# A change to a kernel

A Trainium2 kernel in raw Bass. Each change is traced through the code before it is run; then its result is given, and at the end why.

## The inputs

From the reference program:

~~~python
kernel_name = 'mk_macaron_d1_jaxref_r8_d6fcc6'
~~~

The reference program's inputs, by name, type and shape:

~~~text
L0_attn_x: float32 [32, 256, 128]
L0_attn_Wq: float32 [128, 128]
L0_attn_bq: float32 [128]
L0_attn_Wk: float32 [128, 128]
L0_attn_bk: float32 [128]
L0_attn_Wv: float32 [128, 128]
L0_attn_bv: float32 [128]
L0_attn_Wo: float32 [128, 128]
L0_attn_bo: float32 [128]
L0_attn_phase_modulators: float32 [16, 16]
L0_attn_interference_weights: float32 [16]
L0_ffn_cn_w1: float32 [128, 128]
L0_ffn_cn_b1: float32 [128]
L0_ffn_cn_w2: float32 [128, 64]
L0_ffn_cn_b2: float32 [64]
L0_ffn_cn_w3: float32 [64, 32]
L0_ffn_cn_b3: float32 [32]
L0_ffn_cn_w4: float32 [32, 1]
L0_ffn_cn_b4: float32 [1]
L0_ffn_gc_w1: float32 [128, 64]
L0_ffn_gc_b1: float32 [64]
L0_ffn_gc_w2: float32 [64, 32]
L0_ffn_gc_b2: float32 [32]
L0_ffn_gc_w3: float32 [32, 1]
L0_ffn_gc_b3: float32 [1]
L0_ffn_adaptive_range: float32 [1]
~~~

## The kernel

This version passes the check below. Parts that the changes do not touch are left out, as marked.

~~~python
from contextlib import ExitStack
import numpy as np
import concourse.bass as bass
from concourse import mybir
ALU = mybir.AluOpType
ACT = mybir.ActivationFunctionType
AX = mybir.AxisListType
F32 = mybir.dt.float32
I32 = mybir.dt.int32
U32 = mybir.dt.uint32
P = 128
BATCH, SEQ = 32, 256
TOKENS = BATCH * SEQ
TILES = TOKENS // P
HEADS, HD, WL = 16, 8, 16
GROUPS, HPG = 4, 4
STRIP = 32
QUADS, BPQ = BATCH // 4, 4
QTOK = BPQ * SEQ
BANK = 512
SCALE = 1.0 / np.sqrt(HD)
KERR = 2.7e-18 * 1000000.0
LN_EPS = 1e-5
CYCLES = 3
EXACT_ONE_BOUND = 2.4e-4 / KERR
ROW_NORM2 = 129.0
_WIDTHS = [
# ... lines 28 to 33 left out
_EARLY_WIDTHS = [("wq", P), ("wk", P), ("bq", P), ("bk", P), ("iw", WL), ("pm", HEADS * WL)]
def _columns(widths):
    table, at = {}, 0
    for name, width in widths:
        table[name] = (at, width)
        at += width
    return table, at
COL, PARAM_COLS = _columns(_WIDTHS)
EARLY, EARLY_COLS = _columns(_EARLY_WIDTHS)
GQ, GK, GV, GBV, GKB, GQB = 0, P, 2 * P, 2 * P + STRIP, 2 * P + 2 * STRIP, 2 * P + 2 * STRIP + HPG
GKA = GQB + 1
GCOLS = GKA + 1
def col(params, name, k=0, n=None):
    a, w = COL[name] if name in COL else EARLY[name]
    return params[:, a + k:a + k + (w if n is None else n)]
class Store:
    pass
class Load:
    def __init__(self, nc, ctx, s, x_in, params_in, early_in):
        def sem(name):
            return ctx.enter_context(nc.semaphore(name))
# ... lines 55 to 57 left out
        early = ctx.enter_context(nc.sbuf_tensor("early", [P, EARLY_COLS], F32))
        scratch = ctx.enter_context(nc.sbuf_tensor("guard_scratch", [P, 5 * P], F32))
        angle = ctx.enter_context(nc.sbuf_tensor("guard_angle", [P, 3, HEADS * WL], F32))
        turns = ctx.enter_context(nc.sbuf_tensor("guard_turns", [P, HEADS * WL], I32))
        tops = ctx.enter_context(nc.sbuf_tensor("guard_tops", [P, 4], F32))
        psum = ctx.enter_context(nc.psum_tensor("guard_psum", [P, BANK], F32))
        x_tiles = x_in.rearrange("b (u p) f -> p (b u) f", p=P)
        def sync(sp):
            sp.dma_start(early[:], early_in).then_inc(early_loaded, 16)
            for c in range(s.x_chunks):
                n = TILES // s.x_chunks
                if c == 1:
                    sp.dma_start(s.params[:], params_in).then_inc(params_loaded, 16)
                sp.dma_start(s.x[:, c * n:(c + 1) * n, :], x_tiles[:, c * n:(c + 1) * n, :]).then_inc(s.x_loaded[c], 16)
        def vector(dve):
            nc.vector.memset(scratch[:, 0:P], 1.0).then_inc(ones_set, 1)
# ... lines 74 to 121 left out
        def tensor(pe):
            pe.wait_ge(ones_set, 2)
            pe.wait_ge(squares_ready, 1)
            nc.tensor.matmul(psum[:, 0:2 * P], scratch[:, 0:P], scratch[:, P:3 * P], start=True,
                             stop=True).then_inc(sums_ready, 1)
        def scalar(act):
            act.wait_ge(angle_ready, 1)
            nc.scalar.activation(angle[:, 1, :], angle[:, 0, :], ACT.Sin).then_inc(sine_ready, 1)
            act.wait_ge(sine_ready, 1)
        def vector_late(dve):
            dve.wait_ge(params_loaded, 16)
            ar = col(s.params, "arange")
            nc.vector.tensor_scalar(s.ffn_consts[:, 0:1], ar, 0.3, None, ALU.mult).then_inc(step, 1)
            nc.vector.tensor_scalar(s.ffn_consts[:, 1:2], ar, 0.7, None, ALU.mult).then_inc(step, 1)
            nc.vector.tensor_scalar(s.ffn_consts[:, 2:3], col(s.params, "b4"), 0.5, None, ALU.mult).then_inc(step, 1)
            nc.vector.tensor_scalar(s.ffn_consts[:, 3:4], col(s.params, "gb3"), 0.5, None, ALU.mult).then_inc(step, 1)
            dve.wait_ge(step, 18)
        self.params_loaded = params_loaded
        self.sync, self.vector, self.tensor, self.scalar, self.vector_late = sync, vector, tensor, scalar, vector_late
ST = 16
STEPS = CYCLES * TILES // ST
NORM_GROUPS = TILES // 8
class Norm:
    def __init__(self, nc, ctx, s, tag, psum, bank, keep=None):
        def sem(name):
            return ctx.enter_context(nc.semaphore(f"{name}_{tag}"))
        def sb(name, shape):
            return ctx.enter_context(nc.sbuf_tensor(f"{name}_{tag}", shape, F32))
# ... lines 150 to 163 left out
    def moments_of(self, dve, g):
        nc = self.nc
        if g:
            dve.wait_ge(self.moments_ready, 8 * g)
        for k in range(8):
            nc.vector.bn_stats(self.stats[:, k, :], self.s.x[:, 8 * g + k, :]).then_inc(self.stats_ready, 1)
        for k in range(8):
            dve.wait_ge(self.stats_ready, 8 * g + k + 1)
            nc.vector.bn_aggr(self.moments[:, 8 * g + k, :], self.stats[:, k, :]).then_inc(self.moments_ready, 1)
    def root(self, act, g):
        act.wait_ge(self.moments_ready, 8 * g + 8)
        self.nc.scalar.activation(self.std[:, 8 * g:8 * g + 8], self.moments[:, 8 * g:8 * g + 8, 1], ACT.Sqrt,
                                  bias=self.s.eps[:]).then_inc(self.std_ready, 1)
    def scalars(self, dve, g):
# ... lines 178 to 184 left out
        if self.dve_tiles:
            self.await_scalars(dve, g)
            for k in self.dve_tiles:
                ins = self.nc.vector.tensor_scalar(*self.tile(g, k), ALU.mult, ALU.add)
            ins.then_inc(self.dve_normed, 1)
    def await_scalars(self, eng, g):
        eng.wait_ge(self.scalars_ready, g + 1)
        if g >= self.held:
            eng.wait_ge(self.turned_ready, g - 1)
    def tile(self, g, k):
        t = 8 * g + k
        return (self.normed[:, 8 * (g % self.held) + k, :], self.s.x[:, t, :], self.rstd[:, t:t + 1],
                self.shift[:, t:t + 1])
    def normalise_pool(self, pool, g):
        self.await_scalars(pool, g)
        for k in self.pool_tiles:
            ins = self.nc.gpsimd.tensor_scalar(*self.tile(g, k), ALU.mult, ALU.add)
        ins.then_inc(self.pool_normed, 1)
    def normalise_act(self, act, g):
        self.await_scalars(act, g)
        for k in self.act_tiles:
            dst, rows, rstd, shift = self.tile(g, k)
            ins = self.nc.scalar.activation(dst, rows, ACT.Identity, bias=shift, scale=rstd)
        ins.then_inc(self.act_normed, 1)
    def turn(self, pe, g):
        pe.wait_ge(self.pool_normed, g + 1)
        pe.wait_ge(self.act_normed, g + 1)
        if self.dve_tiles:
            pe.wait_ge(self.dve_normed, g + 1)
        if g >= 2:
            pe.wait_ge(self.ft_ready, g - 1)
        for k in range(8):
            b = self.bank + 2 * (g % 2) + k // 4
            ins = self.nc.tensor.transpose(self.psum[:, b, (k % 4) * P:(k % 4 + 1) * P],
                                           self.normed[:, 8 * (g % self.held) + k, :], col(self.s.params, "ident"))
        ins.then_inc(self.turned_ready, 1)
# ... lines 221 to 233 left out
def norm_phase(nc, s, tag, normed, inputs=None):
    with ExitStack() as ctx:
        psum = ctx.enter_context(nc.psum_tensor(f"ln_psum_{tag}", [P, 4, BANK], F32))
# ... lines 237 to 239 left out
        if load:
            @block.sync
            def _(sp):
                load.sync(sp)
        @block.vector
        def _(dve):
            if load:
                load.vector(dve)
            for g in range(NORM_GROUPS + 1):
                if g < NORM_GROUPS:
                    if load:
                        dve.wait_ge(s.x_loaded[g * s.x_chunks // NORM_GROUPS], 16)
                    norm.moments_of(dve, g)
                if g:
                    norm.scalars(dve, g - 1)
            if load:
                load.vector_late(dve)
        @block.scalar
        def _(act):
            if load:
                load.scalar(act)
            for g in range(NORM_GROUPS + 2):
                if g < NORM_GROUPS:
                    norm.root(act, g)
                if 1 <= g <= NORM_GROUPS:
                    norm.normalise_act(act, g - 1)
                if g >= 2:
                    norm.put(act, g - 2, s.row_sums)
            act.wait_ge(norm.ft_ready, NORM_GROUPS)
        @block.gpsimd
        def _(pool):
            for g in range(NORM_GROUPS):
                norm.normalise_pool(pool, g)
        @block.tensor
        def _(pe):
            if load:
                load.tensor(pe)
                pe.wait_ge(load.params_loaded, 16)
            for g in range(NORM_GROUPS):
                norm.turn(pe, g)
def ffn_phase(nc, s, tag, normed, out):
    with ExitStack() as ctx:
        def sem(name):
            return ctx.enter_context(nc.semaphore(f"{name}_{tag}"))
        def sb(name, shape):
            return ctx.enter_context(nc.sbuf_tensor(f"{name}_{tag}", shape, F32))
# ... lines 286 to 299 left out
        psum = ctx.enter_context(nc.psum_tensor(f"ffn_psum_{tag}", [P, 8, BANK], F32))
# ... lines 301 to 304 left out
        def fresh_tiles(u):
            return bass.ds((u % 2) * ST, ST)
        def h2_of(u, c, n):
            return bass.ds((u % 2) * 2 + c, n)
        def chunk_cols(t, c, n=1):
            return bass.ds((t % 4) * (4 * BANK) + c * BANK, n * BANK)
        def iterations(eng, body, context_layer=None):
            for t in range(4):
                body(t, 0, t, False, t % 2)
                if context_layer is not None and t < 3:
                    context_layer(t)
            for t in range(4, 8):
                body(t, 0, 3, True, t % 2)
            with eng.Fori(4, STEPS // 2) as k:
                for odd in range(2):
                    body(k * 2 + odd, 0, 3, True, odd)
            for t in range(STEPS, STEPS + 3):
                body(t, t - STEPS + 1, 3, False, t % 2)
        @block.tensor
        def _(pe):
            def context_layer(k):
                if k:
                    pe.wait_ge(g_act, k)
                w, rows, hidden = (("gw1", P, s.row_sums), ("gw2", 64, g1), ("gw3", STRIP, g2))[k]
                nc.tensor.matmul(psum[0:(64, STRIP, P)[k], TURN + k % 2, 0:BATCH], col(p, w)[0:rows, :],
                                 hidden[0:rows, :], start=True, stop=True).then_inc(g_mm, 1)
            def turn(t, half, odd):
                if half == 0:
                    pe.wait_ge(rows_ready, t - 3)
                if not isinstance(t, int) or t > 4 or half:
                    pe.wait_ge(ft_ready, (t - 4) * 2 + half)
                for k in range(8):
                    ins = nc.tensor.transpose(psum[:, TURN + k // 4, (k % 4) * P:(k % 4 + 1) * P],
                                              fresh[:, odd * ST + half * 8 + k, :], col(p, "ident"))
                ins.then_inc(turned_ready, 1)
# ... lines 340 to 374 left out
            def layer1(t, half, turns):
                if turns:
                    pe.wait_ge(ft_ready, (t - 4) * 2 + half + 1)
                for c in (2 * half, 2 * half + 1):
                    ins = nc.tensor.matmul(psum[:, L1 + c % 2, :], col(p, "w1"), s.ft[:, chunk_cols(t, c)],
                                           start=True, stop=True)
                ins.then_inc(l1_ready, 1)
# ... lines 382 to 386 left out
        def _(act):
            def context_layer(k):
                act.wait_ge(g_mm, k + 1)
                dst, rows, func, bias, scale = (
                    (g1, 64, ACT.Gelu, col(p, "gb1"), 1.0 / SEQ),
                    (g2, STRIP, ACT.Gelu, col(p, "gb2"), 1.0),
                    (gt, P, ACT.Tanh, s.ffn_consts[:, 3:4], 0.5))[k]
                nc.scalar.activation(dst[0:rows, :], psum[0:rows, TURN + k % 2, 0:BATCH], func, bias=bias[0:rows, :],
                                     scale=scale).then_inc(g_act, 1)
            def put(t, half):
                act.wait_ge(turned_ready, (t - 4) * 2 + half + 1)
                nc.scalar.copy(s.ft[:, chunk_cols(t, 2 * half, 2)],
                               psum[:, TURN:TURN + 2, :].rearrange("p a q -> p (a q)")).then_inc(ft_ready, 1)
            def body(t, lo, hi, turns, odd):
                if hi >= 3:
                    u = t - 3
                    act.wait_ge(l4_ready, u + 1)
                    if not isinstance(t, int) or u >= 4:
                        act.wait_ge(coef_ready, u - 3)
                    nc.scalar.activation(th[:, bass.ds((u % 4) * ST, ST)], psum[:, L4, 0:ST], ACT.Tanh, bias=s.ffn_consts[:, 2:3],
                                         scale=0.5).then_inc(tanh_ready, 1)
                if turns:
                    put(t, 0)
                if lo <= 1 <= hi:
                    act.wait_ge(l2_ready, t)
                    nc.scalar.activation(h2[:, h2_of(t - 1, 0, 2), :], psum[:, L2:L2 + 2, :], ACT.Gelu,
                                         bias=col(p, "b2")).then_inc(h2_ready, 1)
                if turns:
                    put(t, 1)
                if lo <= 0:
                    hidden1(t, 0)
                if lo <= 2 <= hi:
                    act.wait_ge(l3_ready, t - 1)
                    nc.scalar.activation(h3[:], psum[:, L3, :], ACT.Gelu, bias=col(p, "b3")).then_inc(h3_ready, 1)
                if lo <= 0:
                    hidden1(t, 1)
            def hidden1(t, half):
                act.wait_ge(l1_ready, t * 2 + half + 1)
                nc.scalar.activation(h1[:, 2 * half:2 * half + 2, :], psum[:, L1:L1 + 2, :], ACT.Gelu,
                                     bias=col(p, "b1")).then_inc(h1_ready, 1)
            iterations(act, body, context_layer)
            if norm:
                for g in range(NORM_GROUPS + 2):
                    if g < NORM_GROUPS:
                        norm.root(act, g)
                    if 1 <= g <= NORM_GROUPS:
                        norm.normalise_act(act, g - 1)
                    if g >= 2:
                        norm.put(act, g - 2)
                act.wait_ge(norm.ft_ready, NORM_GROUPS)
        @block.gpsimd
        def _(pool):
            with pool.Fori(0, STEPS - 4) as u:
                pool.wait_ge(rows_ready, u + 1)
                nc.gpsimd.tensor_copy(normed[:, bass.ds((u % 4) * ST, ST), :],
                                      fresh[:, fresh_tiles(u), :]).then_inc(rows_kept, 1)
            if norm:
                for g in range(NORM_GROUPS):
                    norm.normalise_pool(pool, g)
        @block.vector
        def _(dve):
# ... lines 448 to 465 left out
            TWIST = ((0, 2, ALU.add), (1, 3, ALU.subtract), (2, 0, ALU.subtract), (3, 1, ALU.add))
            def cycle(u, first):
                product(u, first)
                if not (isinstance(u, int) and u < 2):
                    dve.wait_ge(rows_kept, u - 1)
                    dve.wait_ge(turned_ready, (u - 1) * 2)
                for dst, src, op in TWIST:
                    ins = nc.vector.tensor_tensor(fresh[:, fresh_tiles(u), dst * STRIP:(dst + 1) * STRIP],
                                                  normed[:, bass.ds((u % 4) * ST, ST), dst * STRIP:(dst + 1) * STRIP],
                                                  prod[:, :, src * STRIP:(src + 1) * STRIP], op)
                ins.then_inc(rows_ready, 1)
# ... lines 477 to 486 left out
            def last_cycle(u, k):
                dve.wait_ge(rows_kept, u - 3)
                xs = s.x[:, k * ST:(k + 1) * ST, :]
                product(u, False)
                dve.wait_ge(half_added, k + 1)
                for dst, src, op in TWIST:
                    part = xs[:, :, dst * STRIP:(dst + 1) * STRIP]
                    ins = nc.vector.scalar_tensor_tensor(out=part, in0=prod[:, :, src * STRIP:(src + 1) * STRIP],
                                                         scalar=(0.5 if op == ALU.add else -0.5), in1=part,
                                                         op0=ALU.mult, op1=ALU.add)
                ins.then_inc(x_ready, 1)
# ... lines 498 to 509 left out
        @block.sync
        def _(sp):
            if out is None:
                sp.wait_ge(x_ready, 4)
            else:
                out_tiles = out.rearrange("b (u p) f -> p (b u) f", p=P)
                for k in range(4):
                    sp.wait_ge(x_ready, k + 1)
                    sp.dma_start(out_tiles[:, k * ST:(k + 1) * ST, :], s.x[:, k * ST:(k + 1) * ST, :]).then_inc(stored, 16)
                sp.wait_ge(stored, 16 * 4)
BODIES = QUADS * GROUPS
PAIRS, HPP = 2, 2
PAIR_CELLS = HPP * WL // 2
CELLS = PAIRS * PAIR_CELLS
V1 = HD + 1
OFFLOADED = (6, 14, 18, 26, 30)
PASSES_IN = (
# ... lines 527 to 535 left out
PASS_COUNT = 6
ACT_BODY = 2 * CELLS - len(OFFLOADED)
VEC_SLOT = 4
EXP_TOP = 64 * 2 ** 23
MANTISSA, ONE_BITS, EXPONENT = 0x007FFFFF, 0x3F800000, 0x7F800000
QE, QW, QM, QQ = 37.6797618, 1.54356314, -1.70058876, 14.9355406
def units_through(c):
    return 2 * (c + 1) - sum(1 for at in OFFLOADED if at <= c)
TURNS = [c for c in range(CELLS) for _ in range(1 if c in OFFLOADED else 2)]
assert GROUPS * len(TURNS) % 4 == 0
def slot_of(turn, phase):
    return (phase * len(TURNS) + turn) % 4
def slots_of(c, phase):
    return [slot_of(n, phase) for n, at in enumerate(TURNS) if at == c]
AT = (("st1", (1, 1, 2, 3)), ("k", (4,)), ("q", (5,)), ("turn", (7,)), ("v", (8,)), ("wo", (9,)),
      ("nat", (10, 11, 12, 12, 16, 17, 20, 20)), ("peak", (22,)), ("st0", (24, 24, 28, 28)))
AT_FIRST = (("natx", (0, 0, 1, 1)), ("peakx", (2, 2)), ("st1", (3, 3, 4, 4)), ("k", (5,)), ("q", (6,)), ("v", (8,))) + AT[6:]
def plan_of(first, last):
    plan = [[] for _ in range(CELLS)]
    for kind, cells in AT_FIRST if first else AT:
        for n, c in enumerate(cells):
# ... lines 557 to 568 left out
            elif kind in ("k", "q", "v", "peak") and not last:
                plan[c].append((kind, 0))
    return plan
PROLOGUE = ([("k", 0), ("q", 0)] + [("nat", (0, b)) for b in range(BPQ)] + [("peak", 0)] +
            [("st", (0, b)) for b in range(BPQ)] + [("v", 0)])
BURSTS_FIRST = sum(len(c) for c in plan_of(True, False))
BURSTS = sum(len(c) for c in plan_of(False, False))
assert len(PROLOGUE) % 2 == 0 and BURSTS_FIRST % 2 == 0 and BURSTS % 2 == 0
def place(kind, k, first, last):
    return [x for c in plan_of(first, last) for x in c].index((kind, k))
def bursts_before(i):
    if isinstance(i, int) and i == 0:
        return len(PROLOGUE)
    return (i - 1) * BURSTS + (len(PROLOGUE) + BURSTS_FIRST)
def attention_phase(nc, s):
    with ExitStack() as ctx:
        def sem(name):
            return ctx.enter_context(nc.semaphore(name))
        def sb(name, shape, dt=F32):
            return ctx.enter_context(nc.sbuf_tensor(name, shape, dt))
        staged, work_ready, work_used = sem("staged"), sem("work_ready"), sem("work_used")
        exp_done, vec_exp_done, cell_done = sem("exp_done"), sem("vec_exp_done"), sem("cell_done")
        pass_done, pv_used, v_ready = sem("pass_done"), sem("pv_used"), sem("v_ready")
        zeros_set, sums_ready, fold_step, folded = sem("zeros_set"), sem("z_ready"), sem("fold_step"), sem("folded")
        wo_staged, part_ready = sem("wo_staged"), sem("part_ready")
        rows = sb("rows", [P, QTOK])
        gp = sb("gp", [P, GCOLS])
        wo_now = sb("wo_now", [STRIP + 1, P])
        km = sb("km", [P, BPQ, SEQ])
        qs = sb("qs", [P, BPQ, SEQ])
        v_next = sb("v_next", [P, BPQ, 2, HPG, STRIP])
        v_now = sb("v_now", [P, BPQ, 2, HPG, STRIP])
        peak = sb("peak", [P, BPQ, 2, P])
        st = sb("st", [P, PAIRS, HPP, BPQ, BANK])
        v_const = sb("v_const", [P, BPQ, 2, PAIRS, STRIP])
        ex = sb("ex", [P, VEC_SLOT + 1, BPQ, 2, SEQ])
        bits = sb("bits", [P, BPQ * BANK], U32)
        frac = sb("frac", [P, BPQ * BANK], U32)
        turned = sb("turned", [P, WL // 2, 8, STRIP])
        sums = sb("sums", [P, WL // 2, 8, HPP])
        gain = sb("gain", [P, WL // 2, 8, HPP])
# ... lines 610 to 613 left out
        psum = ctx.enter_context(nc.psum_tensor("att_psum", [P, 8, BANK], F32))
        PV = 4
        block = ctx.enter_context(nc.Block())
        p = s.params
        def body_loop(body):
            for n in range(BODIES):
                body(n, n == 0, n == BODIES - 1, n % GROUPS)
        def taken(eng):
            return eng.If(eng.value_load(s.cos_is_one[0:1, 0:1], min_val=0, max_val=1) == 1)
        def zero(x):
            return isinstance(x, int) and x <= 0
        @block.gpsimd
        def _(pool):
            with taken(pool):
                nc.gpsimd.memset(peak[:], 0.0).then_inc(zeros_set, 1)
                nc.gpsimd.memset(v_next[:], 0.0).then_inc(zeros_set, 1)
                pool.wait_ge(zeros_set, 2)
                nc.gpsimd.memset(att_t[STRIP:STRIP + 1], 1.0 / GROUPS).then_inc(zeros_set, 1)
                pool.wait_ge(zeros_set, 3)
                for j in range(HPG):
                    at = (j % HPP) * V1 + HD
                    nc.gpsimd.memset(v_next[:, :, :, j, at:at + 1], 1.0).then_inc(zeros_set, 1)
        @block.sync
        def _(sp):
            with taken(sp):
                def stage(i, used):
                    if used is not None:
                        sp.wait_ge(work_used, used)
                    sp.dma_start(gp[:], s.groups_in[:, bass.ds((i % GROUPS) * GCOLS, GCOLS)]).then_inc(staged, 16)
                    sp.dma_start(rows[:], s.ft[:, bass.ds((i // GROUPS) * QTOK, QTOK)]).then_inc(staged, 16)
                stage(0, None)
                stage(1, PROLOGUE.index(("v", 0)) + 1)
                stage(2, bursts_before(0) + place("v", 0, True, False) + 1)
                with sp.Fori(1, BODIES - 2) as i:
                    stage(i + 2, bursts_before(i) + (place("v", 0, False, False) + 1))
        @block.scalar
        def _(act):
            with taken(act):
                scale = act.alloc_register("channel_scale")
                nc.scalar.activation(table_call[:], s.eps[:], ACT.Exp)
                def body(i, first, last, phase):
                    for turn, c in enumerate(TURNS):
                        pair, within = c // PAIR_CELLS, c % PAIR_CELLS
                        slot = slot_of(turn, phase)
                        k = sorted(slots_of(c, phase)).index(slot)
                        w = 2 * (within // HPP) + k
                        act.reg_load(scale, s.chan_scale[0:1, bass.ds(
                            phase * (HPG * WL) + (pair * HPP + c % HPP) * WL + w, 1)].bitcast(I32))
                        if turn == 0:
                            act.wait_ge(work_used, PROLOGUE.index(("st", (0, BPQ - 1))) + 1 if first else bursts_before(i))
                        elif within == 0 and TURNS[turn - 1] != c:
                            act.wait_ge(work_used, bursts_before(i) + (place("st", (1, BPQ - 1), first, last) + 1))
                        read = TURNS[turn - 4]
                        if turn >= 4:
                            act.wait_ge(cell_done, i * CELLS + (read + 1))
                        elif not first:
                            act.wait_ge(cell_done, (i - 1) * CELLS + (read + 1))
                        nc.scalar.activation(ex[:, slot].rearrange("p b k q -> p (b k q)"),
                                             st[:, pair, c % HPP].rearrange("p b q -> p (b q)"), ACT.Exp,
                                             scale=scale).then_inc(exp_done, 1)
                body_loop(body)
        @block.tensor
        def _(pe):
            with taken(pe):
                def burst(kind, k, n, slot, i, first, last):
                    if not isinstance(n, int) or n >= 2:
                        pe.wait_ge(work_used, n - 1)
                    n0 = bursts_before(i) if not zero(i + 1) else 0
                    def at(kind, k):
                        return PROLOGUE.index((kind, k)) if zero(i + 1) else place(kind, k, first, last)
                    if kind in ("k", "q"):
                        if kind == "k":
# ... lines 686 to 695 left out
                    elif kind in ("nat", "natx"):
                        h, b = k
                        if k == (0, 0):
                            pe.wait_ge(work_used, n0 + (at("q", 0) + 1))
                        for qc in range(2):
                            for jj in range(HPP):
# ... lines 702 to 705 left out
                    elif kind == "peak":
                        pe.wait_ge(work_used, n)
                        for t in range(8):
                            ins = nc.tensor.transpose(psum[:, slot + t // 4, (t % 4) * P:(t % 4 + 1) * P],
                                                      peak[:, t // 2, t % 2, :], col(p, "ident"))
                    elif kind == "peakx":
                        if k == 0:
                            pe.wait_ge(work_used, n)
                        for t in range(4):
                            ins = nc.tensor.transpose(psum[:, slot, t * P:(t + 1) * P], peak[:, 2 * k + t // 2, t % 2, :],
                                                      col(p, "ident"))
                    elif kind == "st":
                        h, b = k
                        if k == (0, 0) or (first and k == (1, 0)):
                            pe.wait_ge(work_used, n)
                        for kc in range(2):
                            for jj in range(HPP):
                                strip = slice((h * HPP + jj) * STRIP, (h * HPP + jj + 1) * STRIP)
                                ins = nc.tensor.matmul(psum[:, slot + jj, kc * SEQ:(kc + 1) * SEQ],
                                                       km[strip, b, kc * P:(kc + 1) * P], qs[strip, b, :],
                                                       start=(kc == 0), stop=(kc == 1), skip_group_check=True)
                    elif kind == "turn":
                        pe.wait_ge(folded, i * 4)
# ... lines 729 to 731 left out
                    elif kind == "wo":
                        pe.wait_ge(work_used, n if last else n0 + (at("turn", 0) + 1))
                        pe.wait_ge(wo_staged, i)
                        for t in range(8):
                            ins = nc.tensor.matmul(psum[:, slot + t // 4, (t % 4) * P:(t % 4 + 1) * P],
                                                   att_t[:, t // 2, (t % 2) * P:(t % 2 + 1) * P], wo_now[:],
                                                   start=(t % 4 == 0), stop=(t % 4 == 3), skip_group_check=True)
                    ins.then_inc(work_ready, 1)
                def pv(i, c, phase):
                    h, jj, within = c // PAIR_CELLS, c % HPP, c % PAIR_CELLS
                    pe.wait_ge(exp_done, i * ACT_BODY + units_through(c))
                    slots = sorted(slots_of(c, phase))
                    if c in OFFLOADED:
                        order = OFFLOADED.index(c)
                        pe.wait_ge(vec_exp_done, i * len(OFFLOADED) + (order + 1))
                        slots.append(VEC_SLOT)
                    group = i * WL + c // HPP
                    if jj == 0 and not (isinstance(i, int) and group < 4):
                        pe.wait_ge(pv_used, group - 3)
                    if within == 0:
                        pe.wait_ge(v_ready, (i * PAIRS + h) * 2 + 2)
                    bank = PV + (c // HPP) % 4
                    for kc in range(2):
                        for b in range(BPQ):
                            ins = nc.tensor.matmul(psum[STRIP * b:STRIP * (b + 1), bank, :],
                                                   v_now[:, b, kc, h * HPP + jj, :],
                                                   ex[:, slots[0]:slots[1] + 1:slots[1] - slots[0], b, kc, :],
                                                   start=(jj == 0 and kc == 0), stop=(jj == 1 and kc == 1))
                    if c in OFFLOADED:
                        power = (bits, frac)[order % 2][:].bitcast(F32).rearrange("p (b k q) -> p b k q", b=BPQ, k=2)
                        for kc in range(2):
                            for b in range(BPQ):
                                ins = nc.tensor.matmul(psum[STRIP * b:STRIP * (b + 1), bank, SEQ:2 * SEQ],
                                                       v_const[:, b, kc, h, :], power[:, b, kc, :],
                                                       start=False, stop=False, skip_group_check=True)
                    ins.then_inc(cell_done, 1)
                for n, (kind, k) in enumerate(PROLOGUE):
                    burst(kind, k, n, 2 * (n % 2), -1, False, False)
                def body(i, first, last, phase):
                    n0, u = bursts_before(i), 0
                    for c, bursts in enumerate(plan_of(first, last)):
                        for kind, k in bursts:
                            burst(kind, k, n0 + u, 2 * (u % 2), i, first, last)
                            u += 1
                        pv(i, c, phase)
                body_loop(body)
                n0 = bursts_before(BODIES - 1) + 6
                for u, kind in enumerate(("turn", "wo")):
                    burst(kind, 0, n0 + u, 2 * (u % 2), BODIES, False, True)
        @block.vector
        def _(dve):
            with taken(dve):
                def evacuate(kind, k, n, slot, i, first, last):
                    dve.wait_ge(work_ready, n + 1)
                    banks = psum[:, slot:slot + 2, :]
                    n0 = bursts_before(i) if not zero(i + 1) else 0
                    def at(kind, k):
                        return PROLOGUE.index((kind, k)) if zero(i + 1) else place(kind, k, first, last)
                    if kind == "k":
                        dve.wait_ge(staged, (i + 1) * 32 + 32)
                        ins = nc.vector.tensor_scalar(km[:].rearrange("p b q -> p (b q)"),
                                                      banks.rearrange("p a q -> p (a q)"), gp[:, GKA:GKA + 1], None, ALU.add)
                    elif kind == "q":
                        ins = nc.vector.tensor_scalar(qs[:].rearrange("p b q -> p (b q)"),
                                                      banks.rearrange("p a q -> p (a q)"), gp[:, GQB:GQB + 1], None, ALU.add)
                    elif kind == "v":
                        src = psum[:, slot, 0:2 * P].rearrange("p (t h j d) -> p t h j d", t=8, h=PAIRS, j=HPP)
                        bias = gp[:, GBV:GBV + STRIP].rearrange("p (o h j d) -> p o h j d", o=1, h=PAIRS, j=HPP)
                        to = v_next[:].rearrange("p b k (h j) s -> p (b k) h j s", j=HPP)
                        for jj in range(HPP):
                            ins = nc.vector.tensor_tensor(to[:, :, :, jj, jj * V1:jj * V1 + HD], src[:, :, :, jj, :],
                                                          bias[:, :, :, jj, :].to_broadcast([P, 8, PAIRS, HD]), ALU.add)
                    elif kind in ("nat", "natx"):
                        h, b = k
                        to = peak[:, b].rearrange("p c (j s) -> p j c s", s=STRIP)[:, h * HPP:(h + 1) * HPP, :, 0]
                        ins = nc.vector.tensor_reduce(to, banks.rearrange("p j (c q) -> p j c q", c=2), AX.X, ALU.max,
                                                      negate=True)
                    elif kind == "peak":
                        dve.wait_ge(work_used, n0 + (at("q", 0) + 1))
                        strips = slice(0, P // 2 if zero(i + 1) else P)
                        all_q = qs[strips].rearrange("p b q -> p (b q)")
                        ins = nc.vector.tensor_tensor(all_q, all_q, psum[strips, slot:slot + 2, :].rearrange("p a q -> p (a q)"),
                                                      ALU.add)
                    elif kind == "peakx":
                        dve.wait_ge(work_used, PROLOGUE.index(("q", 0)) + 1)
                        some_q = qs[P // 2:P, 2 * k:2 * k + 2].rearrange("p b q -> p (b q)")
                        ins = nc.vector.tensor_tensor(some_q, some_q, psum[P // 2:P, slot, :], ALU.add)
                    elif kind == "st":
                        h, b = k
                        if b == 0 and h == 1 and not first:
                            dve.wait_ge(exp_done, i * ACT_BODY)
                        if b == 0 and h == 0 and not zero(i + 1):
                            dve.wait_ge(exp_done, i * ACT_BODY + units_through(PAIR_CELLS - 1))
                        ins = nc.vector.tensor_copy(st[:, h, :, b, :], banks)
                    elif kind == "turn":
# ... lines 827 to 829 left out
                    elif kind == "wo":
                        cols = s.x[:, bass.ds(((i - 1) // GROUPS) * (2 * BPQ), 2 * BPQ), :].rearrange("p t f -> p (t f)")
                        dve.wait_ge(work_used, n - 2)
                        ins = nc.vector.tensor_tensor(cols, cols, banks.rearrange("p a q -> p (a q)"), ALU.add)
                    ins.then_inc(work_used, 1)
                def exp_pass(name, i, order):
                    c = OFFLOADED[order]
                    unit = i * len(OFFLOADED) + order
                    n, h = unit * (PASS_COUNT - 1), c // PAIR_CELLS
                    whole, part_of = (bits, frac) if order % 2 == 0 else (frac, bits)
                    e = ex[:, VEC_SLOT].rearrange("p b k q -> p (b k q)")
# ... lines 841 to 843 left out
                    if name == "I":
                        dve.wait_ge(work_used, bursts_before(i) + (BPQ if h else 0))
                        if not fresh:
                            dve.wait_ge(vec_exp_done, unit)
                            if order == 0 and len(OFFLOADED) % 2 == 1:
                                dve.wait_ge(cell_done, before)
                        w = 2 * ((c % PAIR_CELLS) // HPP) + 1
                        factor = s.chan_bits[:, bass.ds((i % GROUPS) * (HPG * WL) + (h * HPP + c % HPP) * WL + w, 1)]
                        nc.vector.tensor_scalar(whole[:], st[:, h, c % HPP].rearrange("p b q -> p (b q)"), factor,
                                                float(EXP_TOP), ALU.mult, ALU.add).then_inc(pass_done, 1)
                    elif name == "M":
                        dve.wait_ge(pass_done, n + 1)
                        if not fresh:
                            dve.wait_ge(cell_done, before)
                        nc.vector.tensor_scalar(part_of[:], whole[:], MANTISSA, ONE_BITS, ALU.bitwise_and,
                                                ALU.bitwise_or).then_inc(pass_done, 1)
# ... lines 860 to 876 left out
                def transpose_out(i, g):
                    group = i * WL + g
                    dve.wait_ge(cell_done, group * HPP + HPP)
                    if g % 4 == 0 and not zero(group):
                        dve.wait_ge(folded, i * 4 + g // 4)
# ... lines 882 to 893 left out
                def weight(i, half):
                    h = i * 4 + half
                    n = i * 16 + half * 4
                    dve.wait_ge(fold_step, n + 1)
                    nc.vector.tensor_tensor(both, both, gain[:].rearrange("p w c (j o) -> p (w c) j o", o=1)
                                            .to_broadcast([P, 64, HPP, HD]), ALU.mult).then_inc(fold_step, 1)
                def tree(i, half):
# ... lines 901 to 906 left out
                    dve.wait_ge(fold_step, n + 4)
                    to = att[:, :, (half // 2) * 16:(half // 2) * 16 + 16].rearrange("p c (j d) -> p c j d", d=HD)
                    pair = both[:, 0:8], both[:, 8:16]
                    if half % 2 == 0:
                        nc.vector.tensor_tensor(to, *pair, ALU.add).then_inc(folded, 1)
                    else:
                        nc.vector.tensor_tensor(part[:], *pair, ALU.add).then_inc(part_ready, 1)
                        dve.wait_ge(part_ready, i * 2 + (half + 1) // 2)
                        dve.wait_ge(folded, h)
                        nc.vector.tensor_tensor(to, to, part[:], ALU.add).then_inc(folded, 1)
                def stage_wo(i):
                    nc.vector.tensor_copy(wo_now[:], p[0:STRIP + 1, bass.ds(COL["wo"][0] + ((i - 1) % GROUPS) * P, P)]
                                          ).then_inc(wo_staged, 1)
                def stage_v(h, used):
                    dve.wait_ge(work_used, used)
                    nc.vector.tensor_copy(v_now[:, :, :, h * HPP:(h + 1) * HPP, :].rearrange("p b k j s -> p (b k) (j s)"),
                                          v_next[:, :, :, h * HPP:(h + 1) * HPP, :].rearrange("p b k j s -> p (b k) (j s)")
                                          ).then_inc(v_ready, 1)
                    nc.vector.tensor_scalar(v_const[:, :, :, h, :].rearrange("p b k s -> p (b k) s"),
                                            v_next[:, :, :, h * HPP, :].rearrange("p b k s -> p (b k) s"), QE, None,
                                            ALU.mult).then_inc(v_ready, 1)
                for n, (kind, k) in enumerate(PROLOGUE):
                    if (kind, k) == ("nat", (0, 0)):
                        dve.wait_ge(zeros_set, 1)
                    if (kind, k) == ("v", 0):
                        dve.wait_ge(zeros_set, 3 + HPG)
                    evacuate(kind, k, n, 2 * (n % 2), -1, False, False)
                for h in range(PAIRS):
                    stage_v(h, PROLOGUE.index(("v", 0)) + 1)
                def body(i, first, last, phase):
                    n0, u = bursts_before(i), 0
                    for c, bursts in enumerate(plan_of(first, last)):
                        for kind, k in bursts:
# ... lines 940 to 943 left out
                        if c == 6 and not first:
                            dve.wait_ge(cell_done, i * CELLS)
                            stage_v(1, bursts_before(i))
                        if c == 31 and not last:
                            dve.wait_ge(cell_done, i * CELLS + PAIR_CELLS)
                            stage_v(0, n0 + (place("v", 0, first, last) + 1))
                        if c == 3 and not first:
                            weight(i - 1, 3)
# ... lines 952 to 970 left out
                for u, kind in enumerate(("turn", "wo")):
                    evacuate(kind, 0, n0 + u, 2 * (u % 2), BODIES, False, True)
                dve.wait_ge(work_used, n0 + 2)
def attention_general_phase(nc, s):
    with ExitStack() as ctx:
        def sem(name):
            return ctx.enter_context(nc.semaphore(name))
        def sb(name, shape, dt=F32):
            return ctx.enter_context(nc.sbuf_tensor(name, shape, dt))
# ... lines 980 to 996 left out
        psum = ctx.enter_context(nc.psum_tensor("g_psum", [P, 8, BANK], F32))
        KQ, V, QK, PT, OUT, AT, RES = 0, 1, 2, 3, 4, 5, 7
        block = ctx.enter_context(nc.Block())
        p = s.params
        def loops(eng, head, channel, head_end, batch_end):
            flag = eng.value_load(s.cos_is_one[0:1, 0:1], min_val=0, max_val=1)
            with eng.If(flag == 0):
                with eng.Fori(0, BATCH) as b:
                    with eng.Fori(0, HEADS) as h:
                        n = b * HEADS + h
                        head(b, h, n)
                        with eng.Fori(0, WL) as w:
                            channel(h, w, b * (HEADS * WL) + h * WL + w)
                        head_end(b, h, n)
                    batch_end(b)
        def nothing(*_):
            pass
        @block.sync
        def _(sp):
            with sp.If(sp.value_load(s.cos_is_one[0:1, 0:1], min_val=0, max_val=1) == 0):
                sp.dma_start(all_groups[:], s.groups_in).then_inc(g_loaded, 16)
        @block.vector
        def _(dve):
            def done():
                nc.vector.drain()
            def head(b, h, n):
                dve.wait_ge(g_loaded, 16)
                nc.vector.tensor_copy(gp[:], all_groups[:, bass.ds((h // HPG) * GCOLS, GCOLS)]).then_inc(g_staged, 1)
                nc.vector.tensor_copy(rows[:], s.ft[:, bass.ds(b * SEQ, SEQ)]).then_inc(g_staged, 1)
                done()
# ... lines 1027 to 1039 left out
            def channel(h, w, r):
# ... lines 1041 to 1064 left out
                done()
                nc.vector.tensor_reduce(negmax[:], x[:], AX.X, ALU.max, negate=True).then_inc(g_shifted, 1)
                dve.wait_ge(g_exps, r * 2 + 2)
                nc.vector.reciprocal(gain[:, 0, :], total[:])
# ... lines 1069 to 1075 left out
            def head_end(b, h, n):
                dve.wait_ge(g_turned, n + 1)
                nc.vector.tensor_copy(probs[:], psum[:, PT, :].rearrange("p (a q) -> p a q", a=2)).then_inc(g_probs, 1)
                dve.wait_ge(g_heads_out, n + 1)
                nc.vector.tensor_copy(att[:, :, bass.ds(h * HD, HD)],
                                      psum[:, OUT, 0:2 * HD].rearrange("p (a d) -> p a d", a=2)).then_inc(g_head_in, 1)
            def batch_end(b):
                dve.wait_ge(g_att_turned, b + 1)
                for a in range(2):
                    nc.vector.tensor_copy(att_t[:, a], psum[0:STRIP, AT + a, :].rearrange("p (g q) -> p g q", g=GROUPS)
                                          ).then_inc(g_att_in, 1)
                cols = s.x[:, bass.ds(b * 2, 2), :]
                nc.vector.tensor_tensor(cols, cols, col(p, "bo").rearrange("p (o f) -> p o f", o=1)
                                        .to_broadcast([P, 2, P]), ALU.add)
                done()
                dve.wait_ge(g_result, b + 1)
                nc.vector.tensor_tensor(cols, cols, psum[:, RES, 0:2 * P].rearrange("p (a f) -> p a f", a=2),
                                        ALU.add).then_inc(g_added, 1)
            loops(dve, head, channel, head_end, batch_end)
        @block.scalar
        def _(act):
            def channel(h, w, r):
                act.wait_ge(g_angles, r + 1)
                nc.scalar.activation(sine[:], angle[:], ACT.Sin).then_inc(g_sines, 1)
                act.wait_ge(g_shifted, r + 1)
                for a in range(2):
                    nc.scalar.activation(e[:, a, :], x[:, a, :], ACT.Exp, bias=negmax[:, a:a + 1],
                                         accum_out=total[:, a:a + 1]).then_inc(g_exps, 1)
            loops(act, nothing, channel, nothing, nothing)
        @block.tensor
        def _(pe):
            def head(b, h, n):
                pe.wait_ge(g_staged, n * 2 + 2)
                nc.tensor.matmul(psum[:, KQ, 0:SEQ], gp[:, GK:GK + P], rows[:], start=True, stop=False,
                                 skip_group_check=True)
                nc.tensor.matmul(psum[:, KQ, SEQ:2 * SEQ], gp[:, GQ:GQ + P], rows[:], start=False, stop=True,
                                 skip_group_check=True)
                for k in range(2):
                    ins = nc.tensor.matmul(psum[:, V, k * STRIP:(k + 1) * STRIP], rows[:, k * P:(k + 1) * P],
                                           gp[:, GV:GV + STRIP], start=(k == 0), stop=(k == 1), skip_group_check=True)
                ins.then_inc(g_projected, 1)
                pe.wait_ge(g_operands, n * 3 + 3)
                for a in range(2):
                    ins = nc.tensor.matmul(psum[:, QK, a * SEQ:(a + 1) * SEQ], qs[:, a * P:(a + 1) * P], km[:],
                                           start=(a == 0), stop=(a == 1), skip_group_check=True)
                ins.then_inc(g_scores, 1)
            def head_end(b, h, n):
                pe.wait_ge(g_mixed, n * (2 * WL) + 2 * WL)
                for a in range(2):
                    for k in range(2):
                        ins = nc.tensor.transpose(psum[:, PT, k * SEQ + a * P:k * SEQ + (a + 1) * P],
                                                  mix[:, a, k * P:(k + 1) * P], col(p, "ident"))
                ins.then_inc(g_turned, 1)
                pe.wait_ge(g_probs, n + 1)
                for a in range(2):
                    for k in range(2):
                        ins = nc.tensor.matmul(psum[:, OUT, a * HD:(a + 1) * HD], probs[:, k, a * P:(a + 1) * P],
                                               v[:, k, :], start=(a == 0 and k == 0), stop=(k == 1), skip_group_check=True)
                ins.then_inc(g_heads_out, 1)
            def batch_end(b):
                pe.wait_ge(g_head_in, b * HEADS + HEADS)
                for a in range(2):
                    for g in range(GROUPS):
                        ins = nc.tensor.transpose(psum[0:STRIP, AT + a, g * P:(g + 1) * P],
                                                  att[:, a, g * STRIP:(g + 1) * STRIP], col(p, "ident"))
                ins.then_inc(g_att_turned, 1)
                pe.wait_ge(g_att_in, b * 2 + 2)
                for a in range(2):
                    for g in range(GROUPS):
                        ins = nc.tensor.matmul(psum[:, RES, a * P:(a + 1) * P], att_t[:, a, g, :],
                                               col(p, "wo", g * P, P)[0:STRIP, :], start=(a == 0 and g == 0),
                                               stop=(g == GROUPS - 1), skip_group_check=True)
                ins.then_inc(g_result, 1)
                pe.wait_ge(g_added, b + 1)
            loops(pe, head, nothing, head_end, batch_end)
def build(nc, x_in, params_in, early_in, groups_in, out):
    with ExitStack() as ctx:
        def sb(name, shape, dt=F32):
            return ctx.enter_context(nc.sbuf_tensor(name, shape, dt))
        s = Store()
        s.x_chunks = 8
        s.x_loaded = [ctx.enter_context(nc.semaphore(f"x_loaded_{c}")) for c in range(s.x_chunks)]
# ... lines 1158 to 1168 left out
        with nc.sbuf_tensor("normed_a", [P, TILES, P], F32) as normed:
# ... lines 1170 to 1173 left out
        with nc.sbuf_tensor("normed_c", [P, TILES, P], F32) as normed:
            norm_phase(nc, s, "c", normed)
            ffn_phase(nc, s, "c", normed, out)
def strip_columns(w):
    w = np.asarray(w)
    out = np.zeros(w.shape[:-1] + (GROUPS, HPG, STRIP), w.dtype)
    out[..., 1:1 + HD] = w.reshape(w.shape[:-1] + (GROUPS, HPG, HD))
    return out.reshape(w.shape[:-1] + (GROUPS, P))
def lay_out(d):
    f = np.float32
    par, early = np.zeros((P, PARAM_COLS), f), np.zeros((P, EARLY_COLS), f)
    def put(name, value, rows=P):
        array, a = (par, COL[name][0]) if name in COL else (early, EARLY[name][0])
        array[:rows, a:a + value.shape[-1]] = value
# ... lines 1188 to 1217 left out
    par[STRIP, COL["wo"][0]:COL["wo"][0] + GROUPS * P] = np.tile(d["bo"], GROUPS)
# ... lines 1219 to 1231 left out
def kernel(**inputs):
# ... lines 1233 to 1240 left out
    for name, a in (("x", np.ascontiguousarray(d["x"])), ("params", par), ("early", early), ("groups", grp)):
        arrays[f"in_{name}_dram"] = a
        args.append(nc.dram_tensor(f"in_{name}_dram", a.shape, mybir.dt.from_np(a.dtype), kind="ExternalInput").ap())
    args.append(nc.dram_tensor("out_dram", (BATCH, SEQ, P), F32, kind="ExternalOutput").ap())
# ... lines 1245 to 1248 left out
~~~

## The check

Each version is built for the chip and then run in the instruction-level simulator with its race detector on. The run must end, and the outputs must be finite and agree with the reference within bounds. A version can fail by a data race, a semaphore race, a deadlock, NaN or inf, wrong values, a read of memory that it has not written, or a refusal by the build. The simulator fills memory that was never written with NaN and refuses most reads of bytes that still belong to an earlier tile.

## Change 1, to the kernel above

~~~diff
--- before.py
+++ after.py
@@ -591,6 +591,7 @@
         pass_done, pv_used, v_ready = sem("pass_done"), sem("pv_used"), sem("v_ready")
         zeros_set, sums_ready, fold_step, folded = sem("zeros_set"), sem("z_ready"), sem("fold_step"), sem("folded")
         wo_staged, part_ready = sem("wo_staged"), sem("part_ready")
+        v_moved = [sem(f"v_moved_{h}") for h in range(PAIRS)]
         rows = sb("rows", [P, QTOK])
         gp = sb("gp", [P, GCOLS])
         wo_now = sb("wo_now", [STRIP + 1, P])
@@ -641,11 +642,30 @@
                         sp.wait_ge(work_used, used)
                     sp.dma_start(gp[:], s.groups_in[:, bass.ds((i % GROUPS) * GCOLS, GCOLS)]).then_inc(staged, 16)
                     sp.dma_start(rows[:], s.ft[:, bass.ds((i // GROUPS) * QTOK, QTOK)]).then_inc(staged, 16)
+                def move_v(h, used):
+                    sp.wait_ge(work_used, used)
+                    sp.dma_start(v_now[:, :, :, h * HPP:(h + 1) * HPP, :].rearrange("p b k j s -> p (b k) (j s)"),
+                                 v_next[:, :, :, h * HPP:(h + 1) * HPP, :].rearrange("p b k j s -> p (b k) (j s)")
+                                 ).then_inc(v_moved[h], 16)
+                def next_v(i):
+                    return bursts_before(i) + place("v", 0, i == 0, False) + 1
                 stage(0, None)
+                sp.wait_ge(zeros_set, 3 + HPG)
+                for h in range(PAIRS):
+                    move_v(h, PROLOGUE.index(("v", 0)) + 1)
                 stage(1, PROLOGUE.index(("v", 0)) + 1)
-                stage(2, bursts_before(0) + place("v", 0, True, False) + 1)
-                with sp.Fori(1, BODIES - 2) as i:
-                    stage(i + 2, bursts_before(i) + (place("v", 0, False, False) + 1))
+                for i in range(BODIES - 1):
+                    if i:
+                        sp.wait_ge(cell_done, i * CELLS)
+                        move_v(1, bursts_before(i))
+                    if i + 2 < BODIES:
+                        stage(i + 2, next_v(i))
+                    sp.wait_ge(cell_done, i * CELLS + PAIR_CELLS)
+                    move_v(0, next_v(i))
+                sp.wait_ge(cell_done, (BODIES - 1) * CELLS)
+                move_v(1, bursts_before(BODIES - 1))
+                for h in range(PAIRS):
+                    sp.wait_ge(v_moved[h], BODIES * 16)
         @block.scalar
         def _(act):
             with taken(act):
@@ -749,7 +769,8 @@
                     if jj == 0 and not (isinstance(i, int) and group < 4):
                         pe.wait_ge(pv_used, group - 3)
                     if within == 0:
-                        pe.wait_ge(v_ready, (i * PAIRS + h) * 2 + 2)
+                        pe.wait_ge(v_ready, i * PAIRS + h + 1)
+                        pe.wait_ge(v_moved[h], (i + 1) * 16)
                     bank = PV + (c // HPP) % 4
                     for kc in range(2):
                         for b in range(BPQ):
@@ -795,6 +816,9 @@
                         ins = nc.vector.tensor_scalar(qs[:].rearrange("p b q -> p (b q)"),
                                                       banks.rearrange("p a q -> p (a q)"), gp[:, GQB:GQB + 1], None, ALU.add)
                     elif kind == "v":
+                        if not zero(i + 1):
+                            for h in range(PAIRS):
+                                dve.wait_ge(v_moved[h], (i + 1) * 16)
                         src = psum[:, slot, 0:2 * P].rearrange("p (t h j d) -> p t h j d", t=8, h=PAIRS, j=HPP)
                         bias = gp[:, GBV:GBV + STRIP].rearrange("p (o h j d) -> p o h j d", o=1, h=PAIRS, j=HPP)
                         to = v_next[:].rearrange("p b k (h j) s -> p (b k) h j s", j=HPP)
@@ -919,9 +943,6 @@
                                           ).then_inc(wo_staged, 1)
                 def stage_v(h, used):
                     dve.wait_ge(work_used, used)
-                    nc.vector.tensor_copy(v_now[:, :, :, h * HPP:(h + 1) * HPP, :].rearrange("p b k j s -> p (b k) (j s)"),
-                                          v_next[:, :, :, h * HPP:(h + 1) * HPP, :].rearrange("p b k j s -> p (b k) (j s)")
-                                          ).then_inc(v_ready, 1)
                     nc.vector.tensor_scalar(v_const[:, :, :, h, :].rearrange("p b k s -> p (b k) s"),
                                             v_next[:, :, :, h * HPP, :].rearrange("p b k s -> p (b k) s"), QE, None,
                                             ALU.mult).then_inc(v_ready, 1)
~~~

### Trace

1. The hunks, in order.
 - Hunk 1 adds the semaphores `v_moved[0]` and `v_moved[1]`.
 - Hunk 2 (sync): adds `move_v`, a DMA from a half of `v_next` to the same half of `v_now`. It also adds `next_v`, a wait on `zeros_set`, and an unrolled loop in place of `stage(2, ...)` and the `Fori`. New waits use `cell_done` and `work_used`, and the queue ends with waits on `v_moved`.
 - Hunk 3 (`pv`): the `v_ready` count becomes `i * PAIRS + h + 1`, and a wait on `v_moved[h]` is added.
 - Hunk 4 (`evacuate`, "v"): waits on both `v_moved` before writing `v_next`.
 - Hunk 5 (`stage_v`): drops the Vector copy to `v_now` and its `v_ready` increment. The `v_const` write stays.

2. Constants. `BATCH` is 32, so `QUADS` is 8 and `BODIES` is 32. `CELLS` is 2 * 16 = 32 and `PAIR_CELLS` is 16. The prologue has 1+1+4+1+4+1 = 12 bursts, with "v" at index 11, so its wait is `work_used >= 12`.

3. Totals on `v_moved`. Half 0 gets one prologue move plus one for each i in 0..30, which is 32. Half 1 gets one in the prologue, 30 for i = 1..30, and one after the loop, which is also 32. The final wait `BODIES * 16` = 512 matches both totals.

4. Staging. The old code issued stages 0, 1 and 2, then i+2 for i = 1..29, ending at 31. The new code issues `stage(i + 2, ...)` for i = 0..29, also ending at 31. The threshold is `next_v(i)`, where `i == 0` selects the first plan. This gives 12 + place + 1 for i = 0, and the old expression for later i. The counts agree. `staged` still receives 32 per stage, in the same order.

5. `v_ready` counts. The prologue `stage_v` calls bring it to 1 and 2. Body 0 at c == 31 makes 3, and body 1 at c == 6 makes 4. `pv` asks for 1 and 2 in body 0, and 3 and 4 in body 1. In body 31 it asks for 63 and 64. Stages through body 30's c == 31 total 2 + 1 + 30*2 = 63, and c == 6 of body 31 gives 64. The dropped increment is matched by the changed count. No other printed wait names `v_ready`; lines 841 to 843, 940 to 943 and 952 to 970 are left out and are not guessed at.

6. First move: are all bytes of `v_next` written before the DMA reads them? Pool writes zeros (one increment of `zeros_set`) and then four ones columns. The `peak` and `att_t` memsets bring the total to 2 + 1 + 4 = 7. `sp.wait_ge(zeros_set, 3 + HPG)` is 7, reachable only when all have finished. The value columns come from the "v" evacuation: two `tensor_tensor` instructions with the increment on the last. The Trainium skill's page on VectorE says the next op does not start until the pipe empties, though one that is not held starts earlier. It adds that this is not a visibility fence for a following reader. The reader here waits on the second instruction's completion semaphore, and the first instruction is one whole instruction older. `move_v` waits for `work_used >= 12`, so both sources are ordered before the read.

7. Later moves, reading `v_next`. Half 0 for body i+1 waits for `work_used >= next_v(i)`, which counts the evacuation that wrote it. Half 1 for body i+1 is issued in loop trip i+1 after `bursts_before(i + 1)`, later still. Could the next "v" evacuation overwrite a half still being copied? In body 0 it waits for both semaphores at 16, the prologue moves. In body 5 it waits for 96, which is six moves: prologue plus trips 0..4 for half 0, and prologue plus trips 1..5 for half 1. That is exactly the set reading the old contents. Body 31 has no "v". The overwrite is ordered behind the full DMA increments. On the Vector queue itself, `stage_v(1)` at c == 6 reads `v_next` before "v" at c == 8 writes it, and Vector's own wait on `pass_done` for the "M" pass at c == 7, issued after `stage_v(1)`, stands between the two.

8. Later moves, writing `v_now`. Half 0 for body i+1 waits for `cell_done >= i * 32 + 16`. The last reader of half 0 in body i is c = 15, whose increment makes the count i*32 + 16, and its increment sits on the last matmul; the skill says MATMULs start and complete in program order. Half 1 for body i waits for `cell_done >= i * 32`, meaning c = 31 of body i-1 has finished. While half 0 is written, `pv` reads half 1; indices j 0..1 and 2..3 are separate 64-element runs of each 128-element row. Both write-after-read pairs close.

9. New reads by TensorE. `pe.wait_ge(v_moved[h], (i + 1) * 16)` stands at `within == 0`, which is c = 0 and c = 16. Body 0 needs 16 on each. Body 1 c = 0 needs 32 on half 0, sent by trip 0; c = 16 needs 32 on half 1, sent by trip 1. Body 31 c = 16 needs 512, sent by the move after the loop.

10. Can two moves be in flight on one semaphore, so that partial increments mix? The next half 0 move follows `cell_done` for c = 15, which follows TensorE's wait for the full previous count at c = 0. The next half 1 move follows c = 31, behind the wait at c = 16. The Vector waits in "v" are also settled before the next increments, since those moves require `work_used` counts that the evacuation itself makes. So every multiple of 16 belongs to one finished DMA, and separate semaphores keep the halves apart. No mixing is possible.

11. Deadlock over the sync queue order. The prologue moves need Pool's memsets, which wait for nothing outside Pool, and twelve evacuations, which need only stage 0 from the sync queue. Stage 1 then waits for 12 again. Trip 0: stage 2 waits for "v" of body 0 at c = 8; Vector there needs `v_moved` at 16, already issued. The "k" evacuation at c = 5 of body 0 needs `staged >= 64`, from stage 1, also issued. Then `cell_done >= 16` needs TensorE to pass c = 15, which uses half 0 only.

12. Middle trip, i = 5. Sync waits for `cell_done >= 160`, all of body 4. Vector at c == 6 of body 5 waits for the same 160, so this adds no dependency on later work. The move of half 1 needs `work_used >= bursts_before(5)`, met by body 4's bursts. Vector at c = 8 then waits for 96 on half 1; that DMA has no remaining prerequisite. Stage 6, for body 5's "k", was issued in trip 4 before the `cell_done >= 144` wait. Body 6's c = 0 needs the half 0 move of trip 5, whose waits are "v" of body 5 and c = 15 of body 5, both earlier. No cycle.

13. Last trips. Trip 30 skips staging, waits for `cell_done >= 976` and moves half 0 for body 31. Then `cell_done >= 992` permits the last half 1 move. Body 31's c = 16 waits on it. The ending waits hold the sync engine until both halves land, so nothing outlives the buffers.

14. Operand legality. Both sides are SBUF, F32, shape [128, 8, 64], partitions in dim 0, innermost run contiguous at 256 bytes, row step 128 elements. No cast, no accumulate, so the sync queue is allowed. With 128 partitions over 16 engines there are 64 data descriptors per engine, far below 65,535. The skill's DMA page says transfers below 512 B do a read-modify-write. It does not say that neighbouring bytes outside the run are at risk, and the runs are whole 256-byte pieces, so this remains only a small doubt. No SBUF tensor is added, and two semaphores are a small growth.

15. Names in the hunk 4 loop. `for h in range(PAIRS)` sets `h` inside `evacuate`, but the "v" branch reads no `h` afterwards in Python; the rearrange strings use `h=PAIRS`. Harmless.

16. Weighing. No fault was found. The riskiest access is the asynchronous DMA read of `v_next` beside the next "v" evacuation, closed by `dve.wait_ge(v_moved[h], (i + 1) * 16)` for both halves. The next riskiest, the write of `v_now` under running matmuls, closes with `sp.wait_ge(cell_done, i * CELLS + PAIR_CELLS)` and its `i * CELLS` partner. The forecast is a pass, with leftover doubt about the unprinted lines.

Verdict before the run: it passes the check (chance of passing: 90 in 100).

### Result

The version passed the check. It also gave the right result on a Trainium2 chip.

## Why change 1 passed

A near version failed with a semaphore race:

~~~text
SemaphoreRace: PE (I-8195) waits for semaphore $171 v_moved >= 16, which can be met by SP (I-2080) (incremented it to 16) and also by SP (I-2082) (incremented it to 32): on hardware the wait may pass after either.
~~~

From that version to this one:

~~~diff
--- before.py
+++ after.py
@@ -591,5 +591,6 @@
         pass_done, pv_used, v_ready = sem("pass_done"), sem("pv_used"), sem("v_ready")
         zeros_set, sums_ready, fold_step, folded = sem("zeros_set"), sem("z_ready"), sem("fold_step"), sem("folded")
-        wo_staged, part_ready, v_moved = sem("wo_staged"), sem("part_ready"), sem("v_moved")
+        wo_staged, part_ready = sem("wo_staged"), sem("part_ready")
+        v_moved = [sem(f"v_moved_{h}") for h in range(PAIRS)]
         rows = sb("rows", [P, QTOK])
         gp = sb("gp", [P, GCOLS])
@@ -646,5 +647,5 @@
                     sp.dma_start(v_now[:, :, :, h * HPP:(h + 1) * HPP, :].rearrange("p b k j s -> p (b k) (j s)"),
                                  v_next[:, :, :, h * HPP:(h + 1) * HPP, :].rearrange("p b k j s -> p (b k) (j s)")
-                                 ).then_inc(v_moved, 16)
+                                 ).then_inc(v_moved[h], 16)
                 def next_v(i):
                     return bursts_before(i) + place("v", 0, i == 0, False) + 1
@@ -664,5 +665,6 @@
                 sp.wait_ge(cell_done, (BODIES - 1) * CELLS)
                 move_v(1, bursts_before(BODIES - 1))
-                sp.wait_ge(v_moved, BODIES * PAIRS * 16)
+                for h in range(PAIRS):
+                    sp.wait_ge(v_moved[h], BODIES * 16)
         @block.scalar
         def _(act):
@@ -769,5 +771,5 @@
                     if within == 0:
                         pe.wait_ge(v_ready, i * PAIRS + h + 1)
-                        pe.wait_ge(v_moved, (i * PAIRS + h + 1) * 16)
+                        pe.wait_ge(v_moved[h], (i + 1) * 16)
                     bank = PV + (c // HPP) % 4
                     for kc in range(2):
@@ -816,5 +818,6 @@
                     elif kind == "v":
                         if not zero(i + 1):
-                            dve.wait_ge(v_moved, (i + 1) * PAIRS * 16)
+                            for h in range(PAIRS):
+                                dve.wait_ge(v_moved[h], (i + 1) * 16)
                         src = psum[:, slot, 0:2 * P].rearrange("p (t h j d) -> p t h j d", t=8, h=PAIRS, j=HPP)
                         bias = gp[:, GBV:GBV + STRIP].rearrange("p (o h j d) -> p o h j d", o=1, h=PAIRS, j=HPP)
~~~

The copy into `v_now` is now a DMA, and in the prologue both halves are issued back to back after the same `work_used` count. Nothing makes the second wait for the first to land. What keeps this right is one semaphore per half: `.then_inc(v_moved[h], 16)`, with `pe.wait_ge(v_moved[h], (i + 1) * 16)` in `pv`. Before body 0 only one DMA can bring `v_moved[0]` to 16.

The near version put both moves on one `v_moved`. Its first PE wait, `(i * PAIRS + h + 1) * 16` = 16, could be met by either of two SP instructions, I-2080 or I-2082, likely the two prologue moves. The skill's DMA page gives the rule: completion is not FIFO per issuing engine, and DMAs in flight that share a semaphore can fill each other's count, so those that are waited for separately need one each.

Within one half, the next move cannot start early. It waits for `cell_done` of cell 15 (half 0) or cell 31 (half 1), and those cells run after TensorE's wait for the previous full count. Reuse of `v_next` is held by `dve.wait_ge(v_moved[h], (i + 1) * 16)` for both halves, and reuse of `v_now` by the two `cell_done` waits.

The trace in hindsight. The forecast was right. Step 10 decided it, with step 3 for the totals. Step 10 tests later moves of the same half and closes with separate semaphores; it does not spell out the pair in flight together in the prologue.

Step 4 holds: `bursts_before(0)` is 12 and `place` returns the index of the "v" burst, so 12 + place + 1 is the count through that burst for i = 0.

Recounted: 32 moves per half, 512 at the end, `v_ready` 63 then 64, `cell_done` 16, 160, 144, 976, 992. Steps 5 and 12 lean on partly left-out body lines. The pass on simulator and chip settles the doubt in step 14 about 256-byte runs for this run only.

To carry over. When an engine copy becomes several DMAs that can be in flight together, check that each wait's count can be reached only by the DMAs it names, with a semaphore of its own for each in-flight transfer that is waited for separately, and that both the source's rewrite and the destination's last reader are waited on.
